# A change to a kernel

A Trainium2 kernel in raw Bass. Each change is traced through the code before it is run; then its result is given, and at the end why.

## The inputs

From the reference program:

~~~python
kernel_name = 'mk_decoder_postln_d1_seqx_r4_d24b9d'
~~~

The reference program's inputs, by name, type and shape:

~~~text
x: float32 [4, 1024, 256]
ctx_768: float32 [4, 77, 192]
L0_attn_g: float32 [256]
L0_attn_w_qkv: float32 [3072, 256]
L0_attn_w_out: float32 [256, 1024]
L0_attn_pm: float32 [2, 16, 16, 64]
L0_xattn_Wq: float32 [256, 256]
L0_xattn_bq: float32 [256]
L0_xattn_Wk: float32 [192, 256]
L0_xattn_bk: float32 [256]
L0_xattn_Wv: float32 [192, 256]
L0_xattn_bv: float32 [256]
L0_xattn_Wo: float32 [256, 256]
L0_xattn_bo: float32 [256]
L0_ffn_gate_w: float32 [8, 256]
L0_ffn_w_gate: float32 [8, 256, 352]
L0_ffn_w_up: float32 [8, 256, 352]
L0_ffn_w_down: float32 [8, 352, 256]
L0_ffn_sw_gate: float32 [256, 352]
L0_ffn_sw_up: float32 [256, 352]
L0_ffn_sw_down: float32 [352, 256]
L0_ffn_shared_gate_w: float32 [1, 256]
~~~

## The kernel

This version passes the check below. Parts that the changes do not touch are left out, as marked.

~~~python
from contextlib import ExitStack
import concourse.bass as bass
from concourse import mybir
F32 = mybir.dt.float32
BF16 = mybir.dt.bfloat16
F16 = mybir.dt.float16
I32 = mybir.dt.int32
ALU = mybir.AluOpType
ACT = mybir.ActivationFunctionType
AX = mybir.AxisListType
P = 128
D = 256
KD = D // P
H, DH = 16, 64
SEG, MEM = 128, 16
NK = SEG + MEM
HX, DX = 16, 16
NCTX, CCTX = 77, 192
E, I = 9, 352
NE = 8
IT = [(0, 128), (128, 128), (256, 96)]
ROPE_HALF = DH // 2
SCALE = DH ** -0.5
XSCALE = DX ** -0.5
CLAMP = 10000.0
RMS_EPS = 1.1920929e-07
LN_EPS = 1e-5
TT = 512
NB = TT // P
FLAT = (HX // 2) * NCTX
NCH = -(-FLAT // P)
OG = (HX // 2) * (DX + 1)
IP = 384
BB = 8
NQ = 2 * BB + NE - 1
CONTEXT = "ck . cv . cb .".split()
# ... lines 37 to 52 stand in the diff
        if q < NQ:
            pieces += [([("turn", q + 1)] if q + 1 < NQ else []) + [("both", q)]]
        pieces += [([("load", q + 3)] if q + 3 < NQ else []) + ([("flip", q - 1)] if 0 < q <= NQ else [])
                   + ([("back", q - 2)] if q >= 2 else [])]
    pieces[-1] += [("gather", t) for t in range(GATHERS)]
    return pieces
def combine_steps():
    pieces = []
    for t in range(BB):
        pieces += [[("add", t)] + ([("gather", t + GATHERS)] if t + GATHERS < BB else [])]
        if t % NB == NB - 1:
            pieces += [[("fs", t // NB)], [("fr", t // NB)], [("fn", t // NB)]]
    return pieces
M_USE, M_N = {}, 0
_shared = shared_steps()
_order = [step for mark in LAST_ROUTER for step in ([("rank",)] if mark == "kp" else _shared.pop(0) if mark == "+" else [])]
for _step in _order + sum(routed_steps(), []):
    if _step[0] in ("up", "down", "rank", "turn", "both", "flip", "back"):
        M_USE[_step] = M_N
        M_N += 2 if _step[0] in ("up", "both") else 1
CHUNKS = [0, 2, 1, 3, 4, 5]
MAGIC = float(0x5F3759DF)
PASSES = [(0, 0), (0, 1), (1, 0)]
W_SCALE, X_SCALE, H_SCALE = 64.0, 64.0, 32.0
class Ring:
    def __init__(self, sem, name, slots):
        self.slots = slots
        self.filled = [sem(f"{name}_filled{s}") for s in range(slots)]
        self.drained = [sem(f"{name}_drained{s}") for s in range(slots)]
    def full(self, base, k):
        return self.filled[k % self.slots], base + (k // self.slots + 1)
    def free(self, base, k):
        return self.drained[k % self.slots], base + (k // self.slots + 1)
    def done(self, base, k):
        return self.drained[k % self.slots], base + (k // self.slots + 2)
    def credit(self, eng):
        for s in self.drained:
            eng.sem_inc(s, 1)
class Chain:
    def __init__(self, sem, eng):
# ... lines 93 to 100 left out
def rsqrt_steps(dve, chain, out, var, eps, tmp_a, tmp_b):
    chain.then(dve.tensor_scalar(tmp_a, var, eps, None, ALU.add))
    chain.then(dve.tensor_scalar(tmp_b.bitcast(I32), tmp_a.bitcast(I32), 1, None, ALU.logical_shift_right))
    chain.then(dve.tensor_scalar(out.bitcast(I32), tmp_b.bitcast(I32), -1.0, MAGIC, ALU.mult, ALU.add))
# ... lines 105 to 108 left out
def bcast(ap, axis, n):
    shape = list(ap.shape)
    return ap.unsqueeze(axis).broadcast_to(shape[:axis] + [n] + shape[axis:])
# ... lines 112 to 120 left out
def self_attention(nc, dram, keep, y_dram):
# ... lines 122 to 124 left out
    with ExitStack() as ctx:
        def sb(name, shape, dt=F32):
            return ctx.enter_context(nc.sbuf_tensor(name, shape, dt))
# ... lines 128 to 219 left out
        def _(sp):
            for ring in (rt, rq, rs, ro):
                ring.credit(sp)
            for s in (s_roped, s_store[0], s_store[1]):
                sp.sem_inc(s, 1)
# ... lines 225 to 233 left out
            def load(r, at):
                sp.dma_start(x[:, r, :], x_d[bass.ds(at, SEG), :]).then_inc(x_in[r], 16)
                sp.dma_start(rope[:, r, :, :], rope_d[bass.ds(at, SEG), :, :]).then_inc(x_in[r], 16)
            def reload(sg):
                sp.wait_ge(*rt.done(sg.t, sg.tu["x", 1]))
                sp.sem_inc(s_pace, 1)
                sp.wait_ge(s_rope, sg.n + 1)
                sp.sem_inc(s_pace, 1)
                load(sg.nxt, sg.n * SEG + 2 * SEG)
            def reload_residual(sg):
                sp.wait_ge(s_store[sg.cur], sg.turn * 16 + 17)
                sp.sem_inc(s_pace, 1)
                sp.dma_start(xr[:, sg.cur, :], x_d[bass.ds(sg.s * SEG + 2 * SEG, SEG), :]).then_inc(xr_in[sg.cur], 16)
# ... lines 247 to 249 left out
            def store(sg):
                sp.wait_ge(*rq.done(sg.q, sg.qu["y", 1]))
                sp.sem_inc(s_pace, 1)
                sp.dma_start(y_dram[bass.ds(sg.s * SEG, SEG), :], y[:, sg.cur, :]).then_inc(s_store[sg.cur], 16)
# ... lines 254 to 273 left out
        def _(pool):
            pool.memset(kz[:, :, :, :, 0:SEG], 0.0).then_inc(s_static, 1)
            pool.memset(v[:, :, :, DH:DH + 1], 1.0).then_inc(s_static, 1)
            def program(sg):
                for kind, k in sg.steps:
# ... lines 279 to 285 left out
                    if kind == "s" and k % 4 == 3:
                        for p in range(k - 3, k + 1):
                            pool.wait_ge(*rs.done(sg.sc, p))
                        pool.sem_inc(s_step, 1)
# ... lines 290 to 375 left out
        def _(dve):
# ... lines 377 to 400 left out
            def program(sg):
                cur, nxt, n = sg.cur, sg.nxt, sg.n
                for kind, k in sg.steps:
                    use = sg.tu.get((kind, k))
                    if kind == "x" and k == 0:
                        dve.wait_ge(x_in[nxt], sg.nturn * 32 + 32)
                        dve.tensor_copy(rms_seg[:, nxt:nxt + 1], rstd[:, bass.ds(n, 1)])
                        dve.tensor_scalar(rope_r[:, nxt, :, :], rope[:, nxt, :, :], rstd[:, bass.ds(n, 1)], None, ALU.mult).then_inc(s_rope, 1)
# ... lines 409 to 526 left out
def cross_attention_and_experts(nc, dram, keep, y_dram, out):
    batches = dram["ctx_t"].shape[0]
    tiles = dram["x"].shape[0] // TT // batches
    ident = keep["ident"]
    with ExitStack() as ctx:
        def sb(name, shape, dt=F32):
            return ctx.enter_context(nc.sbuf_tensor(name, shape, dt))
# ... lines 534 to 553 left out
        kbd = sb("ctx_k_blocks", [P, KD, HX // 2, NCTX])
        va = sb("ctx_v_and_one", [NCTX, HX, DX + 1])
        vbd = sb("ctx_v_blocks", [P, KD, NCH, OG])
        y1 = sb("y1", [P, 2, NB, D])
        SIL = 3
        def norm_buffers(name):
            return [sb(f"{name}_{part}", shape) for part, shape in (
                ("stats", [P, NB, 6]), ("mean_var", [P, NB, 2]), ("rstd", [P, NB]), ("tmp_a", [P, NB]), ("tmp_b", [P, NB]))]
        ln_attend, ln_final = norm_buffers("ln"), norm_buffers("ln_final")
        x1T = sb("x1_transposed", [P, KD, TT])
        oxT = x1T
        qT = sb("xq_transposed", [P, KD, TT])
        sc = sb("x_scores", [P, 2, KD, NCH * P])
        mx = sb("x_max", [P, 2, HX])
        pT = sb("x_probs_transposed", [P, 2, KD * NCH, P])
        rc = sb("x_recip", [P, HX])
        ox = sb("x_heads", [P, NB, D])
        x2 = sb("x2", [P, BB, D])
        x2T = x1T
        x2s = sb("x2_transposed_split", [P, 2, 2, KD, TT], F16)
        lg = sb("logits", [P, NB, E])
        top = sb("top", [P, 4, NB])
        ex = sb("expert_exp", [P, NB, NE])
        r8 = sb("router_tmp", [P, 4, NB, NE])
        gate = sb("shared_gate", [P, BB])
        sel = sb("chosen", [P, 2, BB, NE])
        wt = sb("choice_weights", [P, 2, BB])
        cum = sb("chosen_before", [P, BB + 1, NE])
        both_sel = sb("chosen_either", [P, BB, NE])
        lower = sb("rank_lower", [P, P])
        ones = sb("ones", [P, P])
        tiles_i = sb("expert_tiles_int", [P, 2, NE], I32)
        run = sb("expert_tiles_running", [P, 2, 2 * NE])
        place = sb("place", [P, BB, NE])
        place_of = sb("place_times_choice", [P, BB, NE])
        place2 = sb("place_chosen", [P, 2, BB])
        idx = sb("pair_place", [P, 2, BB], I32)
        qnum = sb("tile_number", [P, NQ])
        qcmp = sb("tile_past_expert", [P, NQ, NE])
# ... lines 593 to 598 stand in the diff
        hQ = sb("hidden_routed", [P, 2, 2, IP], F16)
        xin = sb("pairs_in", [P, 3, D])
        xq = sb("pairs_transposed_split", [P, 2, 2, KD, P], F16)
        eo = sb("pairs_out", [P, 2, D])
        gath = sb("pairs_gathered", [P, 2, 2, D])
        gathered = [gath[:, 0], gath[:, 1], xin[:, 0:2], eo]
        acc = sb("acc", [P, BB, D])
        fin = sb("out_tile", [P, NB, D])
        pairs_dram = nc.dram_tensor("tokens_by_expert", [NQ * P, D], F32, kind="Internal").ap()
        values_dram = nc.dram_tensor("values_by_expert", [NQ * P, D], F32, kind="Internal").ap()
        ps_t = ctx.enter_context(nc.psum_tensor("ps2_t", [P, 2, 512], F32))
        ps_q = ctx.enter_context(nc.psum_tensor("ps2_q", [P, 2, 512], F32))
        ps_m = ctx.enter_context(nc.psum_tensor("ps2_m", [P, 4, 512], F32))
        T_FIRST = {"tx": 0, "a0": 2, "a1": 5, "a2": 8, "a3": 11, "to": 14, "t2": 16}
        T_N = 18
        Q_K, Q_V, Q_VB, Q_PREP = 0, 1, 2, 6
        Q_FIRST, Q_N = {}, 0
        for step in LAYER + ROUTER:
            if step in ("q", "o", "r") or step[0] in "sw":
                Q_FIRST[step] = Q_N
                Q_N += Q_COST[step[0]]
        RANK = M_USE["rank",]
        H_N = len(IT) * tiles + NQ
        rt = Ring(sem, "x_transpose", 2)
        rq = Ring(sem, "x_project", 2)
        rm = Ring(sem, "x_matrix", 4)
        T_TURNS, Q_TURNS, M_TURNS = T_N * tiles // 2, (Q_PREP + Q_N * tiles) // 2, M_N // 4
        s_w = sem("x_weights_loaded")
        s_ffn = [sem(f"expert_loaded{e}") for e in range(E)]
        s_ctx = sem("ctx_loaded")
        s_static = sem("x_static_ready")
        s_y1 = [sem("y1_loaded0"), sem("y1_loaded1")]
        s_kbd = sem("ctx_k_blocks_ready")
        s_chain = sem("attention_chain")
        s_final = sem("final_norm_chain")
        s_step = sem("stats_waited")
        s_x1 = sem("x1_ready")
        s_x1b = sem("x1_and_bias_ready")
        s_max = sem("x_max_ready")
# ... lines 638 to 642 left out
        s_fin = sem("out_ready")
# ... lines 644 to 648 left out
        s_adopt = sem("batch_adopted")
# ... lines 650 to 658 left out
        s_out = sem("out_stored")
        LN_STEPS = 2 * NB + RSQRT_STEPS
        ROUTER_STEPS = 20
        CHAIN = 2 * LN_STEPS + ROUTER_STEPS
        PLACE_STEPS = 1 + BB + 15
        CHAIN_B = CHAIN * tiles + PLACE_STEPS
        FINAL_B = BB + 2 * LN_STEPS
        block = ctx.enter_context(nc.Block())
        class Tile:
            def __init__(self, i, off, j):
                self.i, self.off, self.j = i, off, j
                self.blocks = self.before(NB)
                self.ip, self.it, self.tQ = self.batches(Q_TURNS), self.before(T_N // 2), Q_PREP + Q_N * j
                self.chain = self.batches(CHAIN_B) + j * CHAIN
                self.im = self.batches(M_TURNS)
            def batches(self, per):
                return self.i * per + self.off * per
            def before(self, per):
                return self.i * (per * tiles) + (self.off * tiles + self.j) * per
            def rows(self):
                return bass.ds(self.before(TT), TT)
        class Stage:
# ... lines 681 to 688 left out
            def steps(self):
                f = self.experts
                pieces = [([("cut", e)], None) for e in range(E)] if self.first else []
                if f:
                    pieces = [([], f)] * LATER + [(piece, f) for piece in routed_steps()]
# ... lines 694 to 698 left out
                for step, a in work:
# ... lines 700 to 703 left out
                    while given < len(pieces) and (given < dot if self.first else given * dots < dot * len(pieces)):
                        yield from ((piece, pieces[given][1]) for piece in pieces[given][0])
                        given += 1
                for piece, of in pieces[given:]:
                    yield from ((step, of) for step in piece)
                combine, shared = combine_steps() if f else [], shared_steps()
                if self.tiles:
                    for step in LAST_ROUTER:
                        if step == "scatter":
                            yield ("scatter",), self.tiles[0]
# ... lines 714 to 719 left out
                    assert not shared, shared
                for piece in combine:
                    yield from ((step, f) for step in piece)
        def each_stage(eng, program):
            program(Stage(0, 0, None, True, first=True))
            with eng.Fori(0, batches - 2) as i:
                program(Stage(i, 1, 0, True))
            program(Stage(batches - 2, 1, 0, False))
            program(Stage(batches - 1, None, 0, False))
        def per_slot(f, n, slots, per=16):
            each = len(range(n % slots, NQ, slots))
            return f.batches(per * each) + per * (n // slots + 1)
        small = [(wq[:, :, :], dram["xWq"].rearrange("(k p) n -> p k n", p=P)),
                 (wk[:, 0, :], dram["xWk"][0:P, :]), (wk[0:CCTX - P, 1, :], dram["xWk"][P:CCTX, :]),
                 (wv[:, 0, :], dram["xWv"][0:P, :]), (wv[0:CCTX - P, 1, :], dram["xWv"][P:CCTX, :]),
                 (wo[:, :, :], dram["xWo"].rearrange("(k p) n -> p k n", p=P)),
                 (bq[:, :], dram["xbq"]), (bk[:, :], dram["xbk"]),
                 (bv[:, :], dram["xbv"].partition_broadcast(NCTX)), (bo[:, :], dram["xbo"].partition_broadcast(P)),
                 (spread[:, :], dram["spread"]), (maskv[:, :, :], dram["maskv"]), (maskk[:, :], dram["maskk"]),
                 (rev[:, :], dram["rev"]), (lower[:, :], dram["lower"]), (qnum[:, :], dram["qnum"]), (gw[:, :, :], dram["router"].rearrange("(k p) e -> p k e", p=P))]
        def staging(e):
            flat = hS32[:, :, :].rearrange("p n t -> p (n t)") if e % 2 else acc[:, 0:6, :].rearrange("p t d -> p (t d)")
            gate, up = (flat[:, w * KD * IP:(w + 1) * KD * IP].rearrange("p (k i) -> p k i", k=KD) for w in range(2))
            return gate, up, (xin if e % 2 else fin)[:, 0:len(IT), :]
        def staged(e):
            gate, up, down = staging(e)
            return [(gate, lambda d: d["w_gate"][e].rearrange("(k p) m -> p k m", p=P)),
                    (up, lambda d: d["w_up"][e].rearrange("(k p) m -> p k m", p=P)),
                    (down[:, 0:2, :], lambda d: d["w_down"][e, 0:2 * P, :].rearrange("(n p) d -> p n d", p=P)),
                    (down[0:I - 2 * P, 2, :], lambda d: d["w_down"][e, 2 * P:I, :])]
        def splits(e):
            gate, up, down = staging(e)
            last = I - 2 * P
            return [(gate, wg[:, :, :, e, :]), (up, wu[:, :, :, e, :]), (down[:, 0:2, :], wd[:, :, e, 0:2, :]),
                    (down[0:last, 2:3, :], wd[0:last, :, e, 2:3, :])]
        @block.sync
        def _(sp):
            for ring in (rt, rq, rm):
                ring.credit(sp)
# ... lines 759 to 764 stand in the diff
                    ctx_t = dram["ctx_t"][bass.ds(a.batches(1), 1), :, :].rearrange("b c k -> (b c) k")
                    sp.dma_start(ctxT[:, 0, :], ctx_t[0:P, :]).then_inc(s_ctx, 16)
                    sp.dma_start(ctxT[0:CCTX - P, 1, :], ctx_t[P:CCTX, :]).then_inc(s_ctx, 16)
                sp.dma_start(y1[:, a.j, :, :], y_dram[a.rows(), :].rearrange("(t p) d -> p t d", p=P)).then_inc(s_y1[a.j], 16)
            for dst, src in small[:4]:
                sp.dma_start(dst, src).then_inc(s_w, 16)
            load(Tile(0, 0, 0))
            for dst, src in small[4:]:
                sp.dma_start(dst, src).then_inc(s_w, 16)
            sp.wait_ge(s_static, 6)
            sp.dma_start(pairs_dram.rearrange("(t p) d -> p t d", p=P), bcast(gath[:, 0, 0, :], 1, NQ)).then_inc(s_zero, 16)
            def program(stage):
                if stage.first:
                    for e in range(E):
                        if e >= 2:
                            sp.wait_ge(s_wlo, e - 1)
                        for dst, part in staged(e):
                            sp.dma_start(dst, part(dram)).then_inc(s_ffn[e], 16)
                for step, a in stage.steps():
                    if step == "n1s" and stage.following(a):
                        sp.wait_ge(s_x2, a.blocks + 1)
                        load(stage.following(a))
                    elif step[0] == "load":
                        q = step[1]
                        if q == 0:
                            sp.wait_ge(s_scat, a.batches(16 * 2 * BB) + 16 * 2 * BB)
                        if q >= 3:
                            sp.wait_ge(*rm.full(a.batches(M_TURNS), M_USE["turn", q - 3]))
                        sp.dma_start(xin[:, q % 3, :], pairs_dram[q * P:(q + 1) * P, :]).then_inc(s_xin[q % 3], 16)
                    elif step[0] == "back":
                        q = step[1]
                        sp.wait_ge(*rm.done(a.batches(M_TURNS), M_USE[step]))
# ... lines 797 to 803 stand in the diff
            sp.wait_ge(s_out, 16 * tiles * batches + 1)
        @block.gpsimd
        def _(pool):
            pool.memset(va[:, :, DX:DX + 1], 1.0).then_inc(s_static, 1)
            pool.memset(sc[:, :, :, FLAT:NCH * P], 0.0).then_inc(s_static, 1)
            pool.memset(ones[:, :], 1.0).then_inc(s_static, 1)
            pool.memset(cum[:, 0, :], 0.0).then_inc(s_static, 1)
            pool.memset(run[:, :, 0:NE], 0.0).then_inc(s_static, 1)
            pool.memset(gath[:, 0, 0, :], 0.0).then_inc(s_static, 1)
            pool.wait_ge(s_w, 16 * len(small))
            def program(stage):
                for step, a in stage.steps():
                    if step == "tx":
                        pool.wait_ge(*rt.full(a.it, T_FIRST["tx"] + 1))
                        for t in range(NB):
                            pool.tensor_tensor(y1[:, a.j, t, :], y1[:, a.j, t, :], bo[:, :], ALU.add).then_inc(s_x1b, 1)
                    elif step[0] == "s" and a:
                        t = int(step[1])
                        pool.wait_ge(s_max, a.blocks + (t + 1))
                        x = sc[:, t % 2, :, 0:FLAT].rearrange("p g (h k) -> p g h k", k=NCTX)
                        pool.tensor_tensor(x, x, bcast(mx[:, t % 2, :].rearrange("p (g h) -> p g h", g=KD), 3, NCTX),
                                           ALU.subtract).then_inc(s_sub, 1)
                    elif step == "t2":
                        for k in range(KD):
                            pool.wait_ge(*rt.done(a.it, T_FIRST["t2"] + k))
                            pool.tensor_tensor(x2s[:, a.j, 1, k, :], x2T[:, k, :], x2s[:, a.j, 0, k, :],
# ... lines 830 to 836 stand in the diff
                            for z in range(2):
                                pool.indirect_dma_start(pairs_dram, bass.IndirectOffsetOnAxis(ap=idx[:, z, t:t + 1], axis=0),
                                                        x2[:, t, :], None).then_inc(s_scat, 16)
# ... lines 840 to 845 stand in the diff
                        if t >= GATHERS:
                            pool.wait_ge(s_add, a.batches(BB) + (t - GATHERS + 1))
# ... lines 848 to 854 stand in the diff
        def _(pe):
            pe.wait_ge(s_w, 16 * len(small))
            pe.wait_ge(s_static, 6)
            rows = [P, CCTX - P]
            def program(stage):
                expert = {}
                def turn(src, use, ready):
                    for k in range(KD):
                        pe.wait_ge(*rt.free(a.it, use + k))
                        for t in range(NB):
                            if k == 0:
                                pe.wait_ge(*ready(t))
                            ins = pe.transpose(ps_t[:, (use + k) % 2, t * P:(t + 1) * P],
                                               src[:, t, k * P:(k + 1) * P], ident[:, :])
                        ins.then_inc(rt.filled[(use + k) % 2], 1)
                def turned(use):
                    for k in range(KD):
                        pe.wait_ge(*rt.done(a.it, use + k))
                def context_keys():
                    pe.wait_ge(s_ctx, a.batches(32) + 32)
                    pe.wait_ge(*rq.free(a.ip, Q_K))
                    for g in range(KD):
                        for k in range(2):
                            ins = pe.matmul(ps_q[:, 0, g * NCTX:(g + 1) * NCTX], wk[0:rows[k], k, g * P:(g + 1) * P],
                                            ctxT[0:rows[k], k, :], start=(k == 0), stop=(k == 1))
                    ins.then_inc(rq.filled[0], 1)
                def context_values():
                    pe.wait_ge(*rq.free(a.ip, Q_V))
                    for k in range(2):
                        ins = pe.matmul(ps_q[0:NCTX, 1, 0:D], ctxT[0:rows[k], k, :], wv[0:rows[k], k, :],
                                        start=(k == 0), stop=(k == 1))
                    ins.then_inc(rq.filled[1], 1)
                def value_blocks():
                    pe.wait_ge(*rq.done(a.ip, Q_V))
                    for u in range(4):
                        pe.wait_ge(*rq.free(a.ip, Q_VB + u))
                        for n in range(3 * u, min(3 * u + 3, KD * NCH)):
                            g, c = n // NCH, n % NCH
                            ins = pe.matmul(ps_q[:, u % 2, (n % 3) * OG:(n % 3 + 1) * OG], spread[:, c * P:(c + 1) * P],
# ... lines 894 to 904 left out
                def scores(t):
                    if t == 0:
                        for g in range(KD):
                            pe.wait_ge(*rq.done(a.ip, a.tQ + Q_FIRST["q"] + g))
                        pe.wait_ge(s_kbd, a.batches(KD) + KD)
# ... lines 910 to 948 left out
                def router():
                    turned(T_FIRST["t2"])
                    use = a.tQ + Q_FIRST["r"]
                    pe.wait_ge(*rq.free(a.ip, use))
                    for t in range(NB):
# ... lines 954 to 956 left out
                    ins.then_inc(rq.filled[use % 2], 1)
                def rank():
                    pe.wait_ge(s_chain, a.batches(CHAIN_B) + (CHAIN * tiles + 1 + BB))
                    pe.wait_ge(*rm.free(a.im, RANK))
                    before, count = ps_m[:, RANK % 4, 0:BB * NE], ps_m[:, RANK % 4, BB * NE:(BB + 1) * NE]
                    pe.matmul(before, lower[:, :], both_sel[:, :, :], start=True, stop=False)
                    pe.matmul(before, ones[:, :], cum[:, 0:BB, :], start=False, stop=True)
                    pe.matmul(count, ones[:, :], cum[:, BB, :], start=True, stop=True).then_inc(rm.filled[RANK % 4], 1)
                def shared_up(j, n):
                    if n == 0:
                        pe.wait_ge(s_wlo, E)
                        pe.wait_ge(s_x2lo, a.batches(KD * tiles) + KD * (j + 2))
                    m0, m = IT[n]
                    for w, mat in enumerate((wg, wu)):
                        use = M_USE["up", j, n] + w
                        pe.wait_ge(*rm.free(a.im, use))
                        for k in range(KD):
                            for p, (zw, zx) in enumerate(PASSES):
                                ins = pe.matmul(ps_m[0:m, use % 4, :], mat[:, zw, k, NE, m0:m0 + m], x2s[:, j, zx, k, :],
                                                start=(k == 0 and p == 0), stop=(k == KD - 1 and p == 2))
                        ins.then_inc(rm.filled[use % 4], 1)
                def shared_down(j, u):
                    if u == 0:
                        pe.wait_ge(s_hlo, a.batches(len(IT) * tiles) + (len(IT) * (j + 1) + SIL))
                    use = M_USE["down", j, u]
                    pe.wait_ge(*rm.free(a.im, use))
                    for t in (2 * u, 2 * u + 1):
                        for n, (m0, m) in enumerate(IT):
                            for p, (zh, zw) in enumerate(PASSES):
                                ins = pe.matmul(ps_m[:, use % 4, (t % 2) * D:(t % 2 + 1) * D],
                                                hS[0:m, n, zh, t * P:(t + 1) * P], wd[0:m, zw, NE, n, :],
                                                start=(n == 0 and p == 0), stop=(n == len(IT) - 1 and p == 2))
                    ins.then_inc(rm.filled[use % 4], 1)
                def turn_pairs(q):
                    use = M_USE["turn", q]
                    pe.wait_ge(s_xin[q % 3], per_slot(a, q, 3))
                    pe.wait_ge(*rm.free(a.im, use))
                    for k in range(KD):
                        ins = pe.transpose(ps_m[:, use % 4, k * P:(k + 1) * P], xin[:, q % 3, k * P:(k + 1) * P], ident[:, :])
# ... lines 996 to 1002 stand in the diff
                    for w, mat in enumerate((wg, wu)):
                        use = M_USE["both", q] + w
                        pe.wait_ge(*rm.free(a.im, use))
                        for k in range(KD):
                            for p, (zw, zx) in enumerate(PASSES):
                                w_e = mat[:, zw, k, :, :].rearrange("p e m -> p (e m)")[:, bass.ds(expert[q], IP)]
                                ins = pe.matmul(ps_m[:, use % 4, 0:IP], xq[:, q % 2, zx, k, :], w_e,
                                                start=(k == 0 and p == 0), stop=(k == KD - 1 and p == 2))
                        ins.then_inc(rm.filled[use % 4], 1)
                def flip(q):
                    use = M_USE["flip", q]
                    pe.wait_ge(*rm.done(a.im, M_USE["both", q] + 1))
                    pe.wait_ge(*rm.free(a.im, use))
                    for n in range(len(IT)):
                        part = slice(n * P, (n + 1) * P)
                        ins = pe.transpose(ps_m[:, use % 4, part], sil[:, (len(IT) * tiles + q) % SIL, part], ident[:, :])
                    ins.then_inc(rm.filled[use % 4], 1)
                def routed_down(q):
                    pe.wait_ge(*rm.done(a.im, M_USE["flip", q]))
                    use = M_USE["back", q]
                    pe.wait_ge(*rm.free(a.im, use))
                    for n, (m0, m) in enumerate(IT):
                        for p, (zh, zw) in enumerate(PASSES):
                            w_t = wd[0:m, zw, :, :, :].rearrange("p e n d -> p (e n d)")[:, bass.ds(expert[q] * (len(IT) * D // IP) + n * D, D)]
                            ins = pe.matmul(ps_m[:, use % 4, 0:D], hQ[0:m, q % 2, zh, n * P:(n + 1) * P], w_t,
                                            start=(n == 0 and p == 0), stop=(n == len(IT) - 1 and p == 2))
                    ins.then_inc(rm.filled[use % 4], 1)
                    expert.pop(q)
                for step, a in stage.steps():
                    if step == "ck":
                        context_keys()
                    elif step == "cv":
                        context_values()
                    elif step == "cb":
                        value_blocks()
                    elif step == "tx":
                        turn(y1[:, a.j], T_FIRST["tx"], lambda t: (s_x1, a.blocks + (t + 2)))
                    elif step == "q":
                        queries()
# ... lines 1042 to 1051 left out
                    elif step == "t2":
                        turn(x2[:, NB * a.j:NB * a.j + NB, :], T_FIRST["t2"], lambda t: (s_x2, a.blocks + (t + 2)))
                    elif step == "r":
                        router()
                    elif step == "kp":
                        rank()
                    elif step[0] == "up":
                        shared_up(*step[1:])
                    elif step[0] == "down":
# ... lines 1061 to 1071 left out
        def _(dve):
            def norm_stats(buffers, chain, src):
                st, ag = buffers[:2]
                for t in range(NB):
# ... lines 1076 to 1078 left out
                dve.sem_inc(s_step, 1)
                for t in range(NB):
# ... lines 1081 to 1086 left out
            def norm_scale(buffers, src, dst, signal):
                _, ag, rstd, _, _ = buffers
                for t in range(NB):
# ... lines 1090 to 1093 left out
            def program(stage):
                chain, final = Chain(s_chain, dve), Chain(s_final, dve)
# ... lines 1096 to 1152 left out
                def chosen(z):
                    return sel[:, z, NB * a.j:NB * a.j + NB, :]
                def first_of(k, vals, m):
                    chain.then(dve.tensor_reduce(m, vals, AX.X, ALU.max))
                    chain.then(dve.tensor_tensor(eq, vals, bcast(m, 2, NE), ALU.is_equal))
                    chain.then(dve.tensor_tensor(eq, eq, bcast(rev[:, :], 1, NB), ALU.mult))
                    chain.then(dve.tensor_reduce(pick, eq, AX.X, ALU.max))
                    chain.then(dve.tensor_tensor(k, eq, bcast(pick, 2, NE), ALU.is_equal))
                def router_shift():
                    use = a.tQ + Q_FIRST["r"]
                    dve.wait_ge(*rq.full(a.ip, use))
                    dve.tensor_scalar(lg[:, :, :], ps_q[:, use % 2, 0:NB * E].rearrange("p (t e) -> p t e", t=NB),
                                      1.0 / X_SCALE, None, ALU.mult).then_inc(rq.drained[use % 2], 1)
                    dve.wait_ge(*rq.done(a.ip, use))
                    chain.then(dve.tensor_reduce(tmp, l8, AX.X, ALU.max))
                    chain.then(dve.tensor_tensor(e2, l8, bcast(tmp, 2, NE), ALU.subtract))
                def router_second():
                    chain.then(dve.scalar_tensor_tensor(out=e2, in0=chosen(0), scalar=-2.0, in1=ex[:, :, :], op0=ALU.mult, op1=ALU.add))
                    first_of(chosen(1), e2, m2)
                def router_weights():
                    blocks = slice(NB * a.j, NB * a.j + NB)
                    chain.then(dve.tensor_tensor(tmp, m1, m2, ALU.add))
                    chain.then(dve.tensor_scalar(tmp, tmp, W_SCALE * H_SCALE, None, ALU.mult))
                    chain.then(dve.reciprocal(tmp, tmp))
                    chain.then(dve.tensor_tensor(wt[:, 0, blocks], m1, tmp, ALU.mult))
                    chain.then(dve.tensor_tensor(wt[:, 1, blocks], m2, tmp, ALU.mult))
                    chain.then(dve.tensor_scalar(gate[:, blocks], gate[:, blocks], 1.0, W_SCALE * H_SCALE, ALU.add, ALU.mult))
                    chain.then(dve.reciprocal(gate[:, blocks], gate[:, blocks]))
                    assert chain.at == CHAIN, chain.at
                def count_before():
                    chain.start(a.batches(CHAIN_B) + tiles * CHAIN)
                    chain.then(dve.tensor_tensor(both_sel[:, :, :], sel[:, 0], sel[:, 1], ALU.add))
                    for t in range(BB):
                        chain.then(dve.tensor_tensor(cum[:, t + 1, :], cum[:, t, :], both_sel[:, t, :], ALU.add))
                def find_places():
                    dve.wait_ge(*rm.full(a.im, RANK))
                    chain.then(dve.tensor_scalar(tiles_i[:, 0, :], ps_m[:, RANK % 4, BB * NE:(BB + 1) * NE], P - 1.0, None, ALU.add))
                    chain.then(dve.tensor_scalar(tiles_i[:, 1, :], tiles_i[:, 0, :], 7, None, ALU.logical_shift_right))
                    chain.then(dve.tensor_copy(run[:, 0, NE:], tiles_i[:, 1, :]))
                    for n, far in enumerate((1, 2, 4)):
                        src, dst = run[:, n % 2], run[:, (n + 1) % 2]
                        chain.then(dve.tensor_tensor(dst[:, NE:], src[:, NE:], src[:, NE - far:2 * NE - far], ALU.add))
                    upto = run[:, 1]
                    dve.scalar_tensor_tensor(out=place[:, :, :], in0=bcast(upto[:, NE - 1:2 * NE - 1], 1, BB), scalar=float(P),
                                             in1=ps_m[:, RANK % 4, 0:BB * NE].rearrange("p (t e) -> p t e", t=BB),
                                             op0=ALU.mult, op1=ALU.add).then_inc(rm.drained[RANK % 4], 1)
                    dve.wait_ge(*rm.done(a.im, RANK))
                    for z in range(2):
                        chain.then(dve.tensor_tensor(place_of[:, :, :], place[:, :, :], sel[:, z], ALU.mult))
                        chain.then(dve.tensor_reduce(place2[:, z, :], place_of[:, :, :], AX.X, ALU.add))
                    chain.then(dve.tensor_copy(idx[:, :, :], place2[:, :, :]))
                    chain.then(dve.tensor_tensor(qcmp[:, :, :], bcast(qnum[:, :], 2, NE), bcast(upto[:, NE:], 1, NQ), ALU.is_ge))
# ... lines 1205 to 1211 stand in the diff
                    dve.wait_ge(*rm.full(a.im, use + 1))
                    h = sil[0:cols[0], k % SIL, 0:cols[1]]
                    dve.scalar_tensor_tensor(out=h, in0=ps_m[0:cols[0], (use + 1) % 4, 0:cols[1]], scalar=H_SCALE / (W_SCALE * X_SCALE),
# ... lines 1215 to 1220 stand in the diff
                        ins = dve.scalar_tensor_tensor(out=acc[:, n, :], in0=ps_m[:, use % 4, (t % 2) * D:(t % 2 + 1) * D],
                                                       scalar=gate[:, n:n + 1], in1=x2[:, n, :], op0=ALU.mult, op1=ALU.add)
# ... lines 1223 to 1228 stand in the diff
                                             ).then_inc(rm.drained[use % 4], 1)
                def add_routed(t):
                    if t == 0:
                        for u in range(2):
                            for j in range(tiles):
                                dve.wait_ge(*rm.done(a.im, M_USE["down", j, u]))
                    dve.wait_ge(s_gath[t % GATHERS], a.batches(32 * BB // GATHERS) + 32 * (t // GATHERS + 1))
                    def weighted(z):
                        return dve.scalar_tensor_tensor(out=acc[:, t, :], in0=gathered[t % GATHERS][:, z, :], scalar=wt_u[:, z, t:t + 1],
                                                        in1=acc[:, t, :], op0=ALU.mult, op1=ALU.add)
                    final.then(weighted(0))
                    weighted(1).then_inc(s_add, 1)
                for step, a in stage.steps():
                    if step[0] == "cut":
                        e = step[1]
                        dve.wait_ge(s_whi, e + 1)
                        for src, dst in splits(e):
                            ins = dve.scalar_tensor_tensor(out=dst[:, 1], in0=src, scalar=W_SCALE, in1=dst[:, 0],
                                                           op0=ALU.mult, op1=ALU.subtract)
                        ins.then_inc(s_wlo, 1)
                    elif step == "cv":
                        context_values()
                    elif step == "cb":
                        value_blocks()
                    elif step == "n1s":
                        chain.start(a.chain)
                        dve.wait_ge(s_y1[a.j], a.batches(16) + 16)
                        norm_stats(ln_attend, chain, y1[:, a.j])
                    elif step == "n1r" or step == "n2r":
                        norm_root(ln_attend, chain)
                    elif step == "n1n":
                        norm_scale(ln_attend, y1[:, a.j], y1[:, a.j], s_x1)
                    elif step[0] == "s" and a:
                        maxima(int(step[1]))
                    elif step[0] == "a" and a:
                        take(1, int(step[1]))
                    elif step[0] == "w":
                        normalize(int(step[1]))
                    elif step == "o":
# ... lines 1268 to 1272 left out
                    elif step == "n2n":
                        norm_scale(ln_attend, y1[:, a.j], x2[:, NB * a.j:NB * a.j + NB, :], s_x2)
                    elif step == "r1":
                        router_shift()
                    elif step == "r2":
                        dve.wait_ge(s_ex, a.before(2) + 2)
                        first_of(chosen(0), ex[:, :, :], m1)
                    elif step == "r3":
                        router_second()
                    elif step == "r4":
                        router_weights()
                    elif step == "k0":
                        count_before()
                    elif step == "k1":
                        find_places()
                    elif step[0] == "up":
                        _, j, n = step
                        times_up(len(IT) * j + n, M_USE[step], (IT[n][1], TT))
                    elif step[0] == "hi":
                        _, j, n = step
                        k, m = len(IT) * j + n, IT[n][1]
                        dve.wait_ge(s_hhi, a.batches(H_N) + (k + 1))
                        dve.tensor_tensor(hS[0:m, n, 1, :], sil[0:m, k % SIL, :], hS[0:m, n, 0, :], ALU.subtract
                                          ).then_inc(s_hlo, 1)
                    elif step[0] == "down":
# ... lines 1298 to 1302 left out
                    elif step[0] == "flip":
                        q = step[1]
                        use = M_USE[step]
                        dve.wait_ge(s_hhi, a.batches(H_N) + (len(IT) * tiles + q + 1))
                        dve.tensor_tensor(hQ[:, q % 2, 1, :], ps_m[:, use % 4, 0:IP], hQ[:, q % 2, 0, :], ALU.subtract
                                          ).then_inc(rm.drained[use % 4], 1)
                    elif step[0] == "add":
                        if step[1] == 0:
                            final.start(a.batches(FINAL_B))
                        add_routed(step[1])
                    elif step[0] == "fs":
                        h = step[1]
                        dve.wait_ge(s_add, a.batches(BB) + NB * (h + 1))
                        norm_stats(ln_final, final, acc[:, NB * h:NB * h + NB, :])
                    elif step[0] == "fr":
                        norm_root(ln_final, final)
                    elif step[0] == "fn":
                        h = step[1]
                        dve.wait_ge(s_out, a.batches(16 * tiles) + (16 * h + 1))
                        norm_scale(ln_final, acc[:, NB * h:NB * h + NB, :], fin, s_fin)
            each_stage(dve, program)
        @block.scalar
        def _(act):
            act.wait_ge(s_w, 16 * len(small))
            act.wait_ge(s_static, 6)
            def program(stage):
# ... lines 1329 to 1353 left out
                def router_exponentials():
                    act.wait_ge(s_chain, a.chain + (2 * LN_STEPS + 2))
                    act.activation(ex[:, :, :], r8[:, 3, :, :], ACT.Exp).then_inc(s_ex, 1)
                    act.activation(gate[:, NB * a.j:NB * a.j + NB], lg[:, :, NE], ACT.Exp, scale=-1.0).then_inc(s_ex, 1)
                def silu(k, use, cols):
                    act.wait_ge(*rm.full(a.im, use))
                    if k < len(IT) * tiles + SIL:
                        act.wait_ge(s_hlo, a.batches(len(IT) * tiles) + min(max(k + 1, SIL), len(IT) * tiles + SIL))
# ... lines 1362 to 1378 left out
                for step, a in stage.steps():
# ... lines 1380 to 1398 left out
                    elif step == "t2":
                        for k in range(KD):
                            use = T_FIRST["t2"] + k
# ... lines 1402 to 1405 left out
                    elif step == "re":
                        router_exponentials()
                    elif step[0] == "up":
                        _, j, n = step
                        silu(len(IT) * j + n, M_USE[step], (IT[n][1], TT))
                    elif step[0] == "hi":
                        _, j, n = step
                        k, m = len(IT) * j + n, IT[n][1]
                        act.wait_ge(*rm.done(a.im, M_USE["up", j, n] + 1))
# ... lines 1415 to 1432 left out
def constants(np, n):
# ... lines 1434 to 1442 left out
    return {
        "rope": np.stack([cos, sin, -sin], axis=1).astype(np.float32),
# ... lines 1445 to 1454 left out
def laid_out(np, a):
# ... lines 1456 to 1472 left out
    return {
        "x": x.reshape(-1, D), "rope": rope, **pos,
        "attn_g": a["L0_attn_g"].reshape(KD, P).T, "w_qkv": np.concatenate([qk, v], axis=1),
# ... lines 1476 to 1484 left out
def kernel(**inputs):
# ... lines 1486 to 1491 left out
    dram = {k[3:]: nc.dram_tensor(k, v.shape, mybir.dt.from_np(v.dtype), kind="ExternalInput").ap() for k, v in arrays.items()}
# ... lines 1493 to 1496 left out
~~~

## The check

Each version is built for the chip and then run in the instruction-level simulator with its race detector on. The run must end, and the outputs must be finite and agree with the reference within bounds. A version can fail by a data race, a semaphore race, a deadlock, NaN or inf, wrong values, a read of memory that it has not written, or a refusal by the build. The simulator fills memory that was never written with NaN and refuses most reads of bytes that still belong to an earlier tile.

## Change 1, to the kernel above

~~~diff
--- before.py
+++ after.py
@@ -37,16 +37,16 @@
 LAYER = ("n1s . n1r . n1n . tx . q . s0 . . s1 . e0 . a0 . w0 s2 . e1 . a1 . w1 s3 . . e2 . a2 . w2 . e3 . a3 . w3 . to . o . "
          "n2s . n2r . n2n .").split()
 ROUTER = "t2 . r . r1 . re . r2 . r3 . r4 .".split()
-LAST_ROUTER = ("t2 + r + c c r1 + c c re c c r2 c + r3 + r4 c c k0 + c c kp c c k1 scatter c + + + + + +").split()
-LATER = 4
+LAST_ROUTER = ("t2 + r + c c r1 + c c re + r2 r3 r4 k0 + kp k1 scatter c c c + + c c c c + + c c c + + +").split()
+LATER = 7
 GATHERS = 4
 Q_COST = {"q": 2, "s": 4, "w": 1, "o": 2, "r": 1}
 def shared_steps():
     pieces = []
     for j in range(2):
-        pieces += [[("up", j, 0)], [("up", j, 1), ("hi", j, 0)], [("up", j, 2), ("hi", j, 1)], [("hi", j, 2)],
-                   [("down", j, 0)], [("down", j, 1)]]
-    return pieces
+        pieces += [[("up", j, 1), ("hi", j, 0)], [("up", j, 2), ("hi", j, 1)], [("hi", j, 2)]]
+        pieces += ([[("up", 1, 0)]] if j == 0 else []) + [[("down", j, 0)], [("down", j, 1)]]
+    return [[("up", 0, 0)]] + pieces
 def routed_steps():
     pieces = [[("load", 0), ("load", 1)], [("load", 2), ("turn", 0)]]
     for q in range(NQ + 2):
@@ -593,6 +593,7 @@
         qexp = sb("tile_expert_f", [P, NQ])
         texp = sb("tile_expert", [P, NQ], I32)
         wt_u = sb("choice_weights_used", [P, 2, BB])
+        idx_u = sb("pair_place_used", [P, 2, BB], I32)
         sil = sb("silu_gate", [P, SIL, TT])
         hS32 = sb("hidden_shared", [P, len(IT), TT])
         hS = hS32[:, :, :].bitcast(F16).rearrange("p n (z t) -> p n z t", z=2)
@@ -759,6 +760,7 @@
             for s in (s_x1, s_x2, s_exp, s_out, s_val[0], s_val[1]):
                 sp.sem_inc(s, 1)
             sp.sem_inc(s_x2lo, KD)
+            sp.sem_inc(s_fin, BB)
             sp.sem_inc(s_hlo, SIL)
             def load(a):
                 if a.j == 0:
@@ -797,7 +799,7 @@
                         sp.dma_start(values_dram[q * P:(q + 1) * P, :], eo[:, q % 2, :]).then_inc(s_val[q % 2], 16)
                     elif step[0] == "fn":
                         h = step[1]
-                        sp.wait_ge(s_fin, a.batches(BB) + (h + 1) * NB)
+                        sp.wait_ge(s_fin, a.batches(BB) + (BB + (h + 1) * NB))
                         sp.dma_start(out[bass.ds(a.batches(BB * P) + h * NB * P, NB * P), :].rearrange("(t p) d -> p t d", p=P),
                                      fin[:, :, :]).then_inc(s_out, 16)
             each_stage(sp, program)
@@ -830,7 +832,7 @@
                                                ALU.subtract).then_inc(s_x2lo, 1)
                     elif step[0] == "scatter":
                         pool.wait_ge(s_zero, 16)
-                        pool.wait_ge(s_adopt, a.batches(1) + 1)
+                        pool.wait_ge(s_chain, a.batches(CHAIN_B) + CHAIN_B)
                         pool.wait_ge(s_x2, a.batches(BB) + BB + 1)
                         pool.sem_inc(s_pace, 1)
                         for t in range(BB):
@@ -840,6 +842,7 @@
                     elif step[0] == "gather":
                         t = step[1]
                         if t == 0:
+                            pool.wait_ge(s_adopt, a.batches(1) + 1)
                             for n in range(2):
                                 last = max(range(n, NQ, 2))
                                 pool.wait_ge(s_val[n], per_slot(a, last, 2) + 1)
@@ -848,7 +851,7 @@
                         pool.sem_inc(s_pace, 1)
                         for z in range(2):
                             pool.indirect_dma_start(gathered[t % GATHERS][:, z, :], None, values_dram,
-                                                    bass.IndirectOffsetOnAxis(ap=idx[:, z, t:t + 1], axis=0)
+                                                    bass.IndirectOffsetOnAxis(ap=idx_u[:, z, t:t + 1], axis=0)
                                                     ).then_inc(s_gath[t % GATHERS], 16)
             each_stage(pool, program)
         @block.tensor
@@ -996,7 +999,7 @@
                     ins.then_inc(rm.filled[use % 4], 1)
                 def routed_up(q):
                     if q == 0:
-                        pe.wait_ge(s_adopt, a.batches(1) + 1)
+                        pe.wait_ge(s_chain, a.batches(CHAIN_B) + CHAIN_B)
                         pe.sem_inc(s_epace, 1)
                     expert[q] = pe.value_load(texp[0:1, q:q + 1], min_val=0, max_val=(NE - 1) * IP)
                     pe.wait_ge(*rm.done(a.im, M_USE["turn", q]))
@@ -1205,7 +1208,6 @@
                     chain.then(dve.tensor_reduce(qexp[:, :], qcmp[:, :, :], AX.X, ALU.add))
                     chain.then(dve.tensor_scalar(qexp[:, :], qexp[:, :], NE - 1.0, float(IP), ALU.min, ALU.mult))
                     chain.then(dve.tensor_copy(texp[:, :], qexp[:, :]))
-                    dve.tensor_copy(wt_u[:, :, :], wt[:, :, :]).then_inc(s_adopt, 1)
                     assert chain.at == PLACE_STEPS, chain.at
                 def times_up(k, use, cols):
                     dve.wait_ge(*rm.done(a.im, use))
@@ -1215,6 +1217,8 @@
                                              in1=h, op0=ALU.mult, op1=ALU.mult).then_inc(rm.drained[(use + 1) % 4], 1)
                 def add_shared(j, u):
                     use = M_USE["down", j, u]
+                    if u == 0:
+                        dve.wait_ge(s_fin, a.batches(BB) + NB * (j + 1))
                     dve.wait_ge(*rm.full(a.im, use))
                     for t in (2 * u, 2 * u + 1):
                         n = NB * j + t
@@ -1223,6 +1227,9 @@
                     ins.then_inc(rm.drained[use % 4], 1)
                 def pairs_lo(q):
                     use = M_USE["turn", q]
+                    if q == 0:
+                        dve.tensor_copy(wt_u[:, :, :], wt[:, :, :])
+                        dve.tensor_copy(idx_u[:, :, :], idx[:, :, :]).then_inc(s_adopt, 1)
                     dve.wait_ge(s_xqhi, a.batches(NQ) + (q + 1))
                     dve.scalar_tensor_tensor(out=xq[:, q % 2, 1], in0=ps_m[:, use % 4, 0:D].rearrange("p (k t) -> p k t", k=KD),
                                              scalar=X_SCALE, in1=xq[:, q % 2, 0], op0=ALU.mult, op1=ALU.subtract
~~~

### Trace

**Step 1. The hunks.**
1. `LAST_ROUTER`, `LATER` 4 to 7, `shared_steps`: step order on every engine, `M_USE`, `ps_m` slots.
2. New `idx_u`, int32 `[P, 2, BB]`, 64 bytes per partition.
3. Credit of 8 on `s_fin`.
4. SP's `fn` wait on `s_fin` raised by 8.
5. `scatter` waits on `s_chain`, not `s_adopt`.
6. `gather` 0 gains the `s_adopt` wait.
7. Gathers index with `idx_u`.
8. `routed_up(0)` waits on `s_chain`.
9. `find_places` loses the `wt_u` copy and its `s_adopt` increment.
10. `add_shared` with u = 0 waits on `s_fin`.
11. `pairs_lo(0)` copies `wt_u` and `idx_u`, then increments `s_adopt`.

**Step 2. Piece counts.** Shared pieces: 1 + 3 + 1 + 2 + 3 + 2 = 12. The new string has 1+1+1+1+1+2+2+3 = 12 plus signs, so `assert not shared` holds. Combine pieces are 8 + 6 = 14, and the `c` marks are 2+2+3+4+3 = 14. Expanded: t2, up00, r, up01 hi00, add0 add1, r1, up02 hi01, add2 add3, re, hi02, r2 r3 r4 k0, up10, kp, k1, scatter, fs0 fr0 fn0, down00, down01, add4..add7, up11 hi10, up12 hi11, fs1 fr1 fn1, hi12, down10, down11.

**Step 3. The `ps_m` ring.** Uses: up00 0-1, up01 2-3, up02 4-5, up10 6-7, rank 8, down00 9, down01 10, up11 11-12, up12 13-14, down10 15, down11 16, turn0 17. `M_N` is 12+4+1+23+46+23+23 = 132, divisible by 4. `M_USE` is derived from the same string, so numbering follows issue order. Can up10 ahead of rank block? It needs uses 2 and 3 drained, by up01, which precedes it everywhere. Rank needs use 4 drained, and down01 needs use 6, drained by the silu of up10. That silu waits for `s_hlo` at `max(k+1, SIL)` = 4: credit 3 plus hi00's increment. hi00 is far earlier on both queues. No cycle.

**Step 4. Hidden buffers of the shared expert.** `sil` slot 0 is reused by k = 3 only after that `s_hlo` wait. `shared_down(0,0)` needs 3 + 3 = 6, met by hi02, which precedes it; j = 1 needs 9, met by hi12. hi10 rewrites `hS` after down00 and down01, and stays behind both in the order. ACT's wait for those reads is the `rm.full` wait in the silu of up11, which PE fills after down01; up11's place behind down01 and ahead of hi10 is unchanged. up10 reads `x2s[:, 1]`, gated by `s_x2lo` at `KD * (j + 2)` = 6 = credit 2 plus two t2 steps of 2.

**Step 5. `acc` between batches.** down00 of batch a writes `acc[:, 0:4]`; batch a-1 still owns `acc`. fn0 is the last reader of 0..3 and comes first. The wait is 8a + 4. For a = 0: 4, met by the credit. For a = 1: 12 = credit 8 + four increments of fn0. down10 waits 8a + 8 = 16, met by fn1. add4..add7 touch only `acc[:, 4:8]`, which down00/down01 leave alone. SP's fn waits for batch 0 are 12 and 16, consistent with the credit. VectorE has passed `>= 8` before its first own increment on `s_fin`, so credit and increments cannot be mistaken for one another. `add_routed(0)` still waits for all four downs.

**Step 6. Early `scatter`.** The former `s_adopt` fired after add7. Now `s_chain` at CHAIN_B × (a+1) fires after k1: find_places has 2+1+3+4+1+1+2+1 = 15 chained steps, plus 1 + BB, so PLACE_STEPS is exact and covers `idx` and `texp`. Is `pairs_dram` still being read by batch a-1? Pool passed `pool.wait_ge(s_val[n], ...)` for the last back of each slot at gather 0, and each back follows its load. That closes it.

**Step 7. `xin` and `eo` as gather targets.** Load 0 waits only for `s_scat`, which can now complete before add6 and add7 have read `xin[:, 0:2]` and `eo`. Could load 0 overwrite them? SP's own queue has fn1 in the same stage: `sp.wait_ge(s_fin, a.batches(BB) + (BB + (h + 1) * NB))`. fs1 waits `s_add` for all eight, and fn1 follows. Load 0 belongs to the next stage, behind that wait. `eo`'s next writer depends on turn, hence load 0. The backs into `values_dram` and the next gather into `gath` depend on the same path.

**Step 8. `idx` and `idx_u`.** k1 rewrites `idx` while gathers 4..7 of the previous batch may be in flight; these read `idx_u`. `idx_u` is rewritten at `pairs_lo(0)` of the next stage, after VectorE's `s_gath` waits for all eight. First read: gather 0, after `s_adopt >= a+1`. Values stay below 23 × 128 = 2944, exact through fp32. The old scatter's read of `idx` ends before the next k1: `pairs_lo(0)` waits `s_xqhi`, reached from turn 0, load 0 and `s_scat`.

**Step 9. `wt_u` without its own increment.** Is the write visible to `weighted`? The Trainium skill says VectorE is strict FIFO, yet that its drain does not make a same-engine read after write safe; a semaphore does. The next instruction, the `idx_u` copy, increments `s_adopt`; Pool waits on it before gather 0, and VectorE waits on `s_gath`. The older copy is behind that increment in one FIFO.

**Step 10. Is `wt` overwritten before the late copy?** Tile 0 of the next batch writes `wt[:, :, 0:4]` in r4 of the same stage. Pieces are 7 + 2 + 23 + 25 = 57; dots about 3 + 26 + 7 + 26 = 62 if the left-out work list is context, layer, router, layer. turn0 is piece index 8, given near dot 9 or 10. r4 stands near dot 35, and n2n (which rewrites `x2`, read by the scatter) near dot 28. `pairs_lo(0)` with its `s_xqhi` wait precedes both. `wt` and `idx` were chained and their completion awaited long before the copy.

**Step 11. PE and gather waits.** `routed_up(0)` needs `texp`, covered by the full chain count. Gather 0's `s_adopt` comes from turn 0, earlier in the order on VectorE, and the copies there wait on nothing from Pool. In the last stage all combine pieces run after the routed ones, with no downs. In the first stage, `cut` readers of `acc`, `fin` and `xin` precede k1 on VectorE, and ACT's part is behind `s_whi`. Space grows by 64 bytes; the total cannot be formed from the printed lines.

**Step 12. Weighing.** No fault survives. The riskiest new access is load 0 into `xin` after the earlier scatter, closed by SP's `s_fin` wait of fn1; next is the late `wt` copy, closed by turn0's place before r4. What remains uncertain are the left-out ACT waits and the exact work list. The forecast is that the version passes.

Verdict before the run: it passes the check (chance of passing: 84 in 100).

### Result

The version passed the check.

## Why change 1 passed

A near version failed with a data race:

~~~text
RaceCondition: Single-core race (core 0)
WRITE(acc) without proper synchronization with prior op READ(acc) which is DVE instruction #2246, but this WRITE is only synchronized with DVE instructions through #2245.
[cut]
~~~

From that version to this one:

~~~diff
--- before.py
+++ after.py
@@ -761,4 +761,5 @@
                 sp.sem_inc(s, 1)
             sp.sem_inc(s_x2lo, KD)
+            sp.sem_inc(s_fin, BB)
             sp.sem_inc(s_hlo, SIL)
             def load(a):
@@ -799,5 +800,5 @@
                     elif step[0] == "fn":
                         h = step[1]
-                        sp.wait_ge(s_fin, a.batches(BB) + (h + 1) * NB)
+                        sp.wait_ge(s_fin, a.batches(BB) + (BB + (h + 1) * NB))
                         sp.dma_start(out[bass.ds(a.batches(BB * P) + h * NB * P, NB * P), :].rearrange("(t p) d -> p t d", p=P),
                                      fin[:, :, :]).then_inc(s_out, 16)
@@ -1217,4 +1218,6 @@
                 def add_shared(j, u):
                     use = M_USE["down", j, u]
+                    if u == 0:
+                        dve.wait_ge(s_fin, a.batches(BB) + NB * (j + 1))
                     dve.wait_ge(*rm.full(a.im, use))
                     for t in (2 * u, 2 * u + 1):
~~~

The tightest place is `acc` between two batches. The new order puts `add_shared(0, 0)` of one batch directly behind `fn` 0 of the previous batch on VectorE, and `norm_scale` there reads `acc[:, NB * h:NB * h + NB, :]`.

The near version had no wait on that read's completion between them; its `rm.full` wait is on TensorE. Its message names a READ(acc), DVE #2246, and a WRITE(acc) ordered only through #2245. The pair is likely an `fn` 0 read and the `add_shared` write of the same block, though the message gives no source lines.

This version adds `dve.wait_ge(s_fin, a.batches(BB) + NB * (j + 1))`. With the credit `sp.sem_inc(s_fin, BB)`, batch 0 needs 4 and 8 and meets both from the 8. Batch 1 needs 12 and 16, which are 8 plus the four or eight increments of the previous `fn` steps. SP's own wait rises by `BB` to match, so the credit cannot release the store of `fin` early.

The rule comes from the message: the checker wants proper synchronization, such as the wait added here, even between a read and a later write on VectorE. The skill calls VectorE strict FIFO and measures only a same-engine read after write as unsafe; whether this write-after-read would harm a chip was not run.

The trace in hindsight. The forecast was right. Step 5 decided it: it named `fn0` as the last reader of blocks 0..3, found the `s_fin` wait, and recounted 4 and 12 for `down00`, 16 for `down10` in batch 1, and 12 and 16 for SP in batch 0. One detail of step 5 is false: `down00` writes only `acc[:, 0:2]`, because `add_shared` takes `t in (2 * u, 2 * u + 1)`, and `down01` writes blocks 2 and 3. The slip is harmless, since the wait at u = 0 precedes both. The piece counts (12 and 14), `M_N` = 132, the 15 chained steps, 57 pieces and 62 dots all recount. Step 10's 62 dots rest on a guess about the left-out work list. The pass settles that doubt for the simulator only.

To carry over. When reordering a software pipeline puts a buffer's next write directly behind its last read, check for a wait on that read's completion even on one engine, and recount every other wait on a semaphore that receives a starting credit.
